# A change to a kernel

A Trainium2 kernel in Tile for eight cores. Each change is traced through the code before it is run; then its result is given, and at the end why.

## The inputs

From the reference program:

~~~python
kernel_name = 'mk_recurrent_d1_jaxref_r2_4894c2'
_drawn_inputs = setup_float32
def setup_float32(seed: int=0):
    np.random.seed(seed)
    _w = jnp.asarray
    def _L0_attn_setup():
        import jax, jax.numpy as jnp
        import numpy as np
        LN_EPS = 1e-05
        key = jax.random.key(0)
        ks = jax.random.split(key, 5)
        B, S, E, H = (4, 512, 512, 16)
        sd = E ** (-0.5)
        return {'x': jax.random.normal(ks[0], (B, S, E), jnp.float32), 'Wq': jax.random.normal(ks[1], (E, E), jnp.float32) * sd, 'Wk': jax.random.normal(ks[2], (E, E), jnp.float32) * sd, 'Wv': jax.random.normal(ks[3], (E, E), jnp.float32) * sd, 'bias_table': jax.random.normal(ks[4], (2 * S - 1, H), jnp.float32) * 0.02, 'ln_gamma': jnp.ones((E,), jnp.float32), 'ln_beta': jnp.zeros((E,), jnp.float32)}
    _L0_attn_in = _L0_attn_setup()
    def _L0_ffn_setup():
        import jax, jax.numpy as jnp
        import numpy as np
        import math
        BETA = 0.9
        THRESHOLD = 1.0
        NUM_STEPS = 5
        ALPHA = 2.0
        @jax.custom_vjp
        def spike_fn(u):
            return (u > 0).astype(u.dtype)
        def _spike_fwd(u):
            return (spike_fn(u), u)
        def _spike_bwd(u, g):
            s = jnp.pi / 2.0 * ALPHA * u
            return (g * (ALPHA / 2.0) / (1.0 + s * s),)
        spike_fn.defvjp(_spike_fwd, _spike_bwd)
        key = jax.random.key(0)
        k1, k2, k3 = jax.random.split(key, 3)
        n_embd = 512
        x = jax.random.normal(k1, (4, 1024, n_embd), dtype=jnp.float32)
        W_fc = jax.random.normal(k2, (4 * n_embd, n_embd), dtype=jnp.float32) / math.sqrt(n_embd)
        W_proj = jax.random.normal(k3, (n_embd, 4 * n_embd), dtype=jnp.float32) / math.sqrt(4 * n_embd)
        return {'x': x, 'W_fc': W_fc, 'W_proj': W_proj}
    _L0_ffn_in = _L0_ffn_setup()
    _d = {'L0_attn_x': _L0_attn_in['x'], 'L0_attn_Wq': _L0_attn_in['Wq'], 'L0_attn_Wk': _L0_attn_in['Wk'], 'L0_attn_Wv': _L0_attn_in['Wv'], 'L0_attn_bias_table': _L0_attn_in['bias_table'], 'L0_attn_ln_gamma': _L0_attn_in['ln_gamma'], 'L0_attn_ln_beta': _L0_attn_in['ln_beta'], 'L0_ffn_W_fc': _L0_ffn_in['W_fc'], 'L0_ffn_W_proj': _L0_ffn_in['W_proj']}
    _x0 = _d['L0_attn_x']
    _d['L0_attn_x'] = jax.random.normal(jax.random.fold_in(jax.random.key(0), 1), (8, 1024, 512), dtype=_x0.dtype)
    del _x0
    return _d
def setup_float32(seed=0):
    import zlib
    import numpy as np
    out = dict(_drawn_inputs(seed))
    spreads = {'L0_attn_ln_gamma': (1.0, 0.2), 'L0_attn_ln_beta': (0.0, 0.1)}
    factors = {'L0_attn_Wq': 6.036, 'L0_attn_Wk': 5.863}
    for name, (base, spread) in spreads.items():
        noise = np.random.default_rng([zlib.crc32(name.encode()), seed]).standard_normal(out[name].shape)
        drawn = base * np.exp(spread * noise) if base else spread * noise
        out[name] = jnp.asarray(drawn.astype(out[name].dtype))
    for name, factor in factors.items():
        out[name] = (out[name] * factor).astype(out[name].dtype)
    return out
def setup_inputs():
    return {k: jnp.asarray(v).astype(jnp.bfloat16) for k, v in setup_float32(0).items()}
~~~

## The kernel

This version passes the check below.

~~~python
import numpy as np
import concourse.bass as bass
import concourse.tile as tile
from concourse import mybir
from concourse.masks import make_identity
BF = mybir.dt.bfloat16
F32 = mybir.dt.float32
AF = mybir.ActivationFunctionType
ALU = mybir.AluOpType
PSUM = bass.MemoryType.PSUM
DRAM = bass.MemoryType.DRAM
S, E, H, D, F = 1024, 512, 16, 32, 2048
NB, EK, FT = 8, 4, 16
SCALE = E ** -0.5
LN_EPS = 1e-5
SHIFT = 4.0
XW = 1152
TABW = 1280
def input_shard_spec():
    return {"L0_attn_x": (("core_a", "core_b", "hbm"), None, None)}
def _spike_count(y):
    mem = np.float32(0.0)
    count = 0
    for _ in range(5):
        reset = np.float32(1.0) if mem - np.float32(1.0) > 0 else np.float32(0.0)
        mem = np.float32(np.float32(np.float32(0.9) * mem) + y) - reset
        count += int(mem - np.float32(1.0) > 0)
    return count
def _spike_thresholds():
    found = []
    for k in range(1, 6):
        lo, hi = np.float32(0.0), np.float32(2.0)
        while np.nextafter(lo, hi) < hi:
            mid = np.float32((lo + hi) / np.float32(2.0))
            if _spike_count(mid) >= k:
                hi = mid
            else:
                lo = mid
        found.append(float(lo))
    return found
def kernel(tc, ins, outs):
    nc = tc.nc
    out = outs[0]
    x_in = ins["L0_attn_x"]
    groups = [list(range(8))]
    thresholds = _spike_thresholds()
    levels = [(k / 5.0) / (1.0 + np.exp(-k / 5.0)) for k in range(1, 6)]
    import contextlib
    with contextlib.ExitStack() as stack:
        pool = lambda name, bufs, **kw: stack.enter_context(tc.tile_pool(name=name, bufs=bufs, **kw))
        const = pool("const", 1)
        raw_pool = pool("raw", 2)
        small = pool("small", 8)
        work = pool("work", 2)
        ppool = pool("p", 18)
        xtoep = pool("xtoep", 2)
        hpool = pool("h", 1)
        gat = pool("gat", 2)
        dram = pool("dram", 1, space=DRAM)
        sc_pool = pool("sc", 2, space=PSUM)
        misc_pool = pool("misc", 2, space=PSUM)
        pv_pool = pool("pv", 2, space=PSUM)
        def misc(shape, dt=F32):
            return misc_pool.tile(shape, dt, name="misc", tag="misc")
        ident = const.tile([128, 128], BF, name="ident")
        make_identity(nc, ident[:])
        negone = const.tile([128, 128], BF, name="negone")
        nc.vector.memset(negone[:], -1.0)
        blk = const.tile([128, 128], BF, name="blk")
        nc.vector.memset(blk[:], 0.0)
        for j in range(4):
            nc.vector.memset(blk[32 * j:32 * j + 32, 32 * j:32 * j + 32], 1.0)
        expo = const.tile([128, 1], F32, name="expo")
        nc.gpsimd.memset(expo[:], 0.5)
        nexpo = const.tile([128, 1], F32, name="nexpo")
        nc.gpsimd.memset(nexpo[:], -0.5)
        x_sb = const.tile([128, NB, E], BF, name="x_sb")
        for t in range(NB):
            nc.sync.dma_start(out=x_sb[:, t, :], in_=x_in[0, t * 128:(t + 1) * 128, :])
        def load_raw(w, rows, cols, r0):
            a = rows // 128
            r = raw_pool.tile([128, a, cols], BF, name="raw", tag="raw")
            nc.sync.dma_start(out=r[:], in_=w[r0:r0 + rows, :].rearrange("(a p) c -> p a c", p=128))
            return r
        xnT = const.tile([128, EK, S], BF, name="xnT")
        xnR = hpool.tile([128, EK, S], BF, name="xnR", tag="hT")
        def norm_stats(src):
            st = small.tile([128, 6], F32, name="st", tag="st")
            nc.vector.bn_stats(st[:], src)
            mv = small.tile([128, 2], F32, name="mv", tag="mv")
            nc.vector.bn_aggr(mv[:], st[:])
            rstd = small.tile([128, 1], F32, name="rstd", tag="rstd")
            nc.gpsimd.tensor_scalar(rstd[:], mv[:, 1:2], LN_EPS, None, op0=ALU.add)
            nc.gpsimd.tensor_tensor(rstd[:], rstd[:], nexpo[:], op=ALU.pow)
            return mv, rstd
        for t in range(NB):
            mv, rstd = norm_stats(x_sb[:, t, :])
            xn = work.tile([128, E], BF, name="xn", tag="xn")
            nc.vector.tensor_scalar(xn[:], x_sb[:, t, :], mv[:, 0:1], rstd[:], op0=ALU.subtract, op1=ALU.mult)
            ps = misc([128, EK, 128], BF)
            for e in range(EK):
                nc.tensor.transpose(ps[:, e, :], xn[:, e * 128:(e + 1) * 128], ident[:])
            nc.scalar.copy(xnT[:, :, t * 128:(t + 1) * 128], ps[:])
            for e in range(EK):
                nc.vector.tensor_copy(xnR[:, e, t * 128:(t + 1) * 128], ps[:, e, ::-1])
        WT = {}
        def transpose_qkv(nm, engine):
            w = ins["L0_attn_W" + nm]
            r = load_raw(w, 512, 512, 0)
            if nm == "q":
                wt = const.tile([128, EK, 512], BF, name="wqT")
            else:
                if "kv" not in WT:
                    WT["kv"] = gat.tile([128, 2, EK, 512], BF, name="wkvT", tag="every")
                wt = WT["kv"][:, 0 if nm == "k" else 1]
            WT[nm] = wt
            for a in range(4):
                ps = misc([128, EK, 128], BF)
                for e in range(EK):
                    nc.tensor.transpose(ps[:, e, :], r[:, a, e * 128:(e + 1) * 128], ident[:])
                engine(wt[:, :, a * 128:(a + 1) * 128], ps[:])
        transpose_qkv("k", nc.vector.tensor_copy)
        transpose_qkv("q", nc.vector.tensor_copy)
        transpose_qkv("v", nc.vector.tensor_copy)
        kT = const.tile([128, 4, S], BF, name="kT")
        qT = const.tile([128, 4, S], BF, name="qT")
        kvar = const.tile([128, 4], F32, name="kvar")
        SH = {}
        def proj_k(g):
            for c in range(2):
                ps = misc([128, 512])
                for e in range(EK):
                    nc.tensor.matmul(ps[:], WT["k"][:, e, g * 128:(g + 1) * 128], xnR[:, e, c * 512:(c + 1) * 512],
                                     start=e == 0, stop=e == EK - 1)
                nc.vector.tensor_copy(kT[:, g, c * 512:(c + 1) * 512], ps[:])
            ksq = work.tile([128, S], BF, name="ksq", tag="ksq", bufs=1)
            nc.vector.tensor_tensor(ksq[:], kT[:, g, :], kT[:, g, :], op=ALU.mult)
            ps = misc([128, 512])
            for c in range(2):
                nc.tensor.matmul(ps[:], blk[:], ksq[:, c * 512:(c + 1) * 512], start=c == 0, stop=c == 1)
            nc.vector.tensor_reduce(kvar[:, g:g + 1], ps[:], axis=mybir.AxisListType.X, op=ALU.add)
            nc.vector.tensor_scalar(kvar[:, g:g + 1], kvar[:, g:g + 1], SHIFT * SHIFT / (D * S), None, op0=ALU.mult)
        def proj_q(g, hf):
            cols = slice(hf * 512, hf * 512 + 512)
            ps = misc([128, 512])
            for e in range(EK):
                nc.tensor.matmul(ps[:], WT["q"][:, e, g * 128:(g + 1) * 128], xnT[:, e, cols],
                                 start=e == 0, stop=e == EK - 1)
            nc.vector.tensor_copy(qT[:, g, cols], ps[:])
            qsq = work.tile([128, 512], BF, name="qsq", tag="qsq", bufs=1)
            nc.vector.tensor_tensor(qsq[:], qT[:, g, cols], qT[:, g, cols], op=ALU.mult)
            ps2 = misc([128, 512])
            nc.tensor.matmul(ps2[:], blk[:], qsq[:], start=True, stop=True)
            msq = work.tile([128, 512], F32, name="msq", tag="msq", bufs=1)
            nc.vector.tensor_scalar(msq[:], ps2[:], kvar[:, g:g + 1], None, op0=ALU.mult)
            sh = work.tile([128, 512], BF, name="shift", tag="shift", bufs=4)
            SH[(g, hf)] = sh
            nc.gpsimd.tensor_tensor(sh[:], msq[:], expo[:].broadcast_to([128, 512]), op=ALU.pow)
        V1 = const.tile([128, NB, H, 34], BF, name="V1")
        nc.gpsimd.memset(V1[:, :, :, 32:33], 1.0)
        def proj_v(tb):
            ps = misc([128, 512])
            for e in range(EK):
                nc.tensor.matmul(ps[:], xnR[:, e, tb * 128:(tb + 1) * 128], WT["v"][:, e, :],
                                 start=e == 0, stop=e == EK - 1)
            nc.vector.tensor_copy(V1[:, tb, :, 0:32], ps[:].rearrange("p (h d) -> p h d", d=32))
        VP = []
        def prefix_v():
            Vp = gat.tile([128, NB - 1, E], BF, name="Vp", tag="every")
            VP.append(Vp)
            acc = work.tile([128, E], F32, name="vacc", tag="vacc", bufs=1)
            for i in range(7):
                v = V1[:, i, :, 0:32]
                av = acc[:].rearrange("p (h d) -> p h d", d=32)
                if i == 0:
                    nc.gpsimd.tensor_copy(av, v)
                else:
                    nc.gpsimd.tensor_tensor(av, av, v, op=ALU.add)
                nc.gpsimd.tensor_copy(Vp[:, i, :], acc[:])
        tabd = dram.tile([H, TABW], BF, name="tabd")
        def table():
            rows = 2 * 512 - 1
            tab = work.tile([128, 8, H], BF, name="tab", tag="tab", bufs=1)
            nc.scalar.dma_start(out=tab[:, 0:7, :], in_=ins["L0_attn_bias_table"][0:896, :].rearrange("(a p) h -> p a h", p=128))
            nc.scalar.dma_start(out=tab[0:127, 7, :], in_=ins["L0_attn_bias_table"][896:rows, :])
            ps = misc([128, 8, 128], BF)
            for a in range(8):
                n = 128 if a < 7 else 127
                nc.tensor.transpose(ps[0:H, a, 0:n], tab[0:n, a, :], ident[0:n, 0:n])
            tabT = work.tile([H, TABW], BF, name="tabT", tag="tabT", bufs=1)
            flat = ps[0:H].rearrange("p a c -> p (a c)")
            nc.vector.tensor_copy(tabT[:, 0:rows], flat[:, 0:rows])
            nc.vector.tensor_copy(tabT[:, rows:TABW], flat[:, rows - 1:rows].broadcast_to([H, TABW - rows]))
            nc.scalar.dma_start(out=tabd[:], in_=tabT[:])
        o_sb = const.tile([128, NB, E], BF, name="o_sb")
        started = set()
        def bias_pair(pr):
            ps = misc([128, NB, 2, 32])
            for jj in range(2):
                h = pr * 2 + jj
                xt = xtoep.tile([128, XW], BF, name="xt", tag="xt")
                src = bass.AP(tabd.tensor, tabd.offset + h * TABW, [[1, 128], [1, XW]])
                nc.sync.dma_start(out=xt[:], in_=src)
                for dd in range(0, -8, -1):
                    nb = NB + dd
                    nc.tensor.matmul(ps[:, 0:nb, jj, :], xt[:, (dd + 7) * 128:(dd + 8) * 128], V1[:, -dd:NB, h, 0:32],
                                     start=dd == 0, stop=False)
                nc.tensor.matmul(ps[:, 1:NB, jj, :], xt[:, 1024:1152], VP[0][:, :, h * 32:h * 32 + 32], start=False, stop=True)
            for hf in range(2):
                ov = o_sb[:, hf * 4:hf * 4 + 4, pr * 64:pr * 64 + 64]
                src = ps[:, hf * 4:hf * 4 + 4].rearrange("p s j d -> p s (j d)")
                if (pr, hf) in started:
                    nc.vector.tensor_tensor(ov, ov, src, op=ALU.add)
                else:
                    nc.vector.tensor_copy(ov, src)
                started.add((pr, hf))
        P = {}
        def burst(u, tb):
            hf, g = divmod(u, 4)
            pp = [ppool.tile([128, 2, 512], BF, name="p", tag="p") for _ in range(2)]
            P[(u, tb)] = pp
            sc = [sc_pool.tile([128, 2, 512], F32, name="sc", tag="sc") for _ in range(2)]
            for j in range(4):
                r = slice(32 * j, 32 * j + 32)
                nc.tensor.matmul(sc[j // 2][:, j % 2, :], kT[r, g, tb * 128:(tb + 1) * 128], qT[r, g, hf * 512:hf * 512 + 512],
                                 start=True, stop=False, tile_position=(32 * j, 0))
            for j in range(4):
                r = slice(32 * j, 32 * j + 1)
                nc.tensor.matmul(sc[j // 2][:, j % 2, :], negone[r, :], SH[(g, hf)][r, :],
                                 start=False, stop=True, tile_position=(32 * j, 0))
            for i in range(2):
                nc.scalar.activation(pp[i][:], sc[i][:], AF.Exp, scale=SCALE)
        rsum = const.tile([128, 2, H, 4], F32, name="rsum")
        def pv(u, i):
            hf, g = divmod(u, 4)
            ps = pv_pool.tile([128, 2, 4, 33], F32, name="pv", tag="pv")
            for jj in range(2):
                j = 2 * i + jj
                h = g * 4 + j
                for sb in range(4):
                    for tb in range(NB):
                        nc.tensor.matmul(ps[:, jj, sb, :], P[(u, tb)][i][:, jj, sb * 128:(sb + 1) * 128], V1[:, tb, h, 0:33],
                                         start=tb == 0, stop=tb == NB - 1)
            h0 = g * 4 + 2 * i
            rs = rsum[:, hf, h0:h0 + 2, :]
            nc.vector.tensor_copy(rs, ps[:, :, :, 32])
            rcp = small.tile([128, 2, 4], F32, name="rcp", tag="rcp")
            nc.vector.reciprocal(rcp[:], rs)
            rb = rcp[:].unsqueeze(3).broadcast_to([128, 2, 4, 32])
            ov = o_sb[:, hf * 4:hf * 4 + 4, h0 * 32:h0 * 32 + 64].rearrange("p s (j d) -> p j s d", j=2)
            if (h0 // 2, hf) in started:
                tmp = work.tile([128, 2, 4, 32], F32, name="tmp", tag="tmp")
                nc.vector.tensor_tensor(tmp[:], ps[:, :, :, 0:32], rb, op=ALU.mult)
                nc.gpsimd.tensor_tensor(ov, ov, tmp[:], op=ALU.add)
            else:
                nc.vector.tensor_tensor(ov, ps[:, :, :, 0:32], rb, op=ALU.mult)
            started.add((h0 // 2, hf))
        wfcT = const.tile([128, EK, F], BF, name="wfcT")
        wpT = const.tile([128, FT, E], BF, name="wpT")
        def transpose_fc(q):
            r = load_raw(ins["L0_ffn_W_fc"], 512, 512, q * 512)
            for a in range(4):
                ps = misc([128, EK, 128], BF)
                for e in range(EK):
                    nc.tensor.transpose(ps[:, e, :], r[:, a, e * 128:(e + 1) * 128], ident[:])
                ft = q * 4 + a
                nc.vector.tensor_copy(wfcT[:, :, ft * 128:(ft + 1) * 128], ps[:])
        def transpose_proj(a):
            r = load_raw(ins["L0_ffn_W_proj"], 128, F, a * 128)
            for f4 in range(4):
                ps = misc([128, 4, 128], BF)
                for i in range(4):
                    ft = f4 * 4 + i
                    nc.tensor.transpose(ps[:, i, :], r[:, 0, ft * 128:(ft + 1) * 128], ident[:])
                nc.vector.tensor_copy(wpT[:, f4 * 4:f4 * 4 + 4, a * 128:(a + 1) * 128], ps[:])
        hT = {}
        def fc(hf, ft):
            if ft == 0:
                hT[hf] = hpool.tile([128, FT, 512], BF, name="hT", tag="hT")
            ps = misc([128, 512])
            for e in range(EK):
                nc.tensor.matmul(ps[:], wfcT[:, e, ft * 128:(ft + 1) * 128], xnT[:, e, hf * 512:hf * 512 + 512],
                                 start=e == 0, stop=e == EK - 1)
            u = work.tile([128, 512], BF, name="u", tag="u")
            nc.vector.tensor_scalar(u[:], ps[:], 0.0, None, op0=ALU.max)
            nc.gpsimd.tensor_tensor(hT[hf][:, ft, :], u[:], u[:], op=ALU.mult)
        g_sb = const.tile([128, NB, E], BF, name="g_sb")
        def proj(hf, tt):
            ps = misc([128, 512])
            for ft in range(FT):
                nc.tensor.matmul(ps[:], hT[hf][:, ft, tt * 128:(tt + 1) * 128], wpT[:, ft, :],
                                 start=ft == 0, stop=ft == FT - 1)
            y = work.tile([128, 512], F32, name="y", tag="y")
            nc.vector.tensor_copy(y[:], ps[:])
            gt = g_sb[:, hf * 4 + tt, :]
            nc.vector.tensor_scalar(gt, y[:], thresholds[0], float(levels[0]), op0=ALU.is_gt, op1=ALU.mult)
            for k in range(1, 5):
                lv = work.tile([128, 512], BF, name="lv", tag="lv")
                nc.vector.tensor_scalar(lv[:], y[:], thresholds[k], float(levels[k]), op0=ALU.is_gt, op1=ALU.mult)
                nc.vector.tensor_tensor(gt, gt, lv[:], op=ALU.max)
        gamma = const.tile([128, E], BF, name="gamma")
        beta = const.tile([128, E], BF, name="beta")
        for t, nm in ((gamma, "gamma"), (beta, "beta")):
            p = ins["L0_attn_ln_" + nm]
            nc.scalar.dma_start(out=t[:], in_=p[:].unsqueeze(0).broadcast_to([128, E]))
        attended = set()
        projected = []
        def try_finish():
            while projected and projected[0][0] in attended:
                hf, tt = projected.pop(0)
                finish_tile(hf * 4 + tt)
        def finish_tile(sb):
            fin = gat.tile([128, E], BF, name="fin", tag="fin")
            every = gat.tile([128, 8, E], BF, name="every", tag="every")
            mv, rstd = norm_stats(o_sb[:, sb, :])
            z = work.tile([128, E], BF, name="z", tag="z")
            nc.vector.tensor_scalar(z[:], o_sb[:, sb, :], mv[:, 0:1], rstd[:], op0=ALU.subtract, op1=ALU.mult)
            nc.vector.tensor_tensor(z[:], z[:], gamma[:], op=ALU.mult)
            nc.vector.tensor_tensor(z[:], z[:], beta[:], op=ALU.add)
            nc.vector.tensor_tensor(z[:], z[:], g_sb[:, sb, :], op=ALU.mult)
            nc.vector.tensor_tensor(fin[:], z[:], x_sb[:, sb, :], op=ALU.add)
            with tc.collective(replica_groups=groups, shared_outs=[every[:]], sems=1) as cc:
                (recv,) = cc.sems
                inc = cc.remote_dma_broadcast_einops(every[:], fin[:], remote_sem=recv, repeat="R p e -> S p R e")
                cc.wait_inc(recv, inc, acquire=[every[:]])
            nc.sync.dma_start(out=out[:, sb * 128:(sb + 1) * 128, :].rearrange("r p e -> p r e"), in_=every[:])
        proj_k(0)
        proj_q(0, 0)
        table()
        filler = []
        def add(cost, fn, *a, by=99):
            filler.append((cost, fn, a, by))
        for tb in range(NB):
            add(1.05, proj_v, tb, by=1)
        for g in range(1, 4):
            add(2.5, proj_k, g, by=g)
            add(1.3, proj_q, g, 0, by=g)
        add(0.0, prefix_v)
        for pr in range(8):
            add(1.4, bias_pair, pr, by=pr // 2 + 2)
        for q in range(4):
            add(1.1, transpose_fc, q)
            for ft in range(q * 4, q * 4 + 4):
                add(1.05, fc, 0, ft)
        for a in range(4):
            add(1.1, transpose_proj, a)
        for tt in range(4):
            add(4.2, proj, 0, tt)
        for ft in range(FT):
            add(1.05, fc, 1, ft)
        for tt in range(4):
            add(4.2, proj, 1, tt)
        late = [(1.3, proj_q, (g, 1), 4 + g) for g in range(4)]
        total = sum(f[0] for f in filler) + 5.2
        credit = 0.0
        def emit(i=0):
            nonlocal credit
            c, fn, a, by = filler.pop(i)
            credit -= c
            fn(*a)
            if fn is proj:
                projected.append(a)
            try_finish()
        for u in range(8):
            while any(f[3] <= u for f in filler):
                emit(next(i for i, f in enumerate(filler) if f[3] <= u))
            if u >= 4:
                pass
            for tb in range(NB):
                burst(u, tb)
                if u > 0 and tb in (0, 1):
                    pv(u - 1, tb)
                    if u == 4 and tb == 1:
                        attended.add(0)
                if tb == 4 and u >= 3 and late:
                    filler.insert(0, late.pop(0))
                credit += total / 64.0
                while filler and credit >= filler[0][0]:
                    emit()
        pv(7, 0)
        pv(7, 1)
        while filler:
            emit()
        attended.add(1)
        try_finish()
~~~

## The check

Each version is built for the chip and then run in the instruction-level simulator with its race detector on. The run must end, and the outputs must be finite and agree with the reference within bounds. A version can fail by a data race, a semaphore race, a deadlock, NaN or inf, wrong values, a read of memory that it has not written, or a refusal by the build. The simulator fills memory that was never written with NaN and refuses most reads of bytes that still belong to an earlier tile. Tile gives a tile its slot at its first write; tiles of one tag take their slots in the order in which the code first writes them, while other ready work may be reordered; a deadlock over slots is found when the kernel is built.

## Change 1, to the kernel above

~~~diff
--- before.py
+++ after.py
@@ -1,3 +1,4 @@
+import contextlib
 import numpy as np
 import concourse.bass as bass
 import concourse.tile as tile
@@ -5,6 +6,8 @@
 from concourse.masks import make_identity
 BF = mybir.dt.bfloat16
 F32 = mybir.dt.float32
+I32 = mybir.dt.int32
+U16 = mybir.dt.uint16
 AF = mybir.ActivationFunctionType
 ALU = mybir.AluOpType
 PSUM = bass.MemoryType.PSUM
@@ -14,10 +17,19 @@
 SCALE = E ** -0.5
 LN_EPS = 1e-5
 SHIFT = 4.0
+SUM_LO, SUM_HI = 1e-30, 1e30
 XW = 1152
 TABW = 1280
+MESH = ("core_a", "core_b", "hbm")
 def input_shard_spec():
-    return {"L0_attn_x": (("core_a", "core_b", "hbm"), None, None)}
+    return {
+        "L0_attn_x": (MESH, None, None),
+        "L0_attn_Wq": (("core_a", "core_b"), "hbm"),
+        "L0_attn_Wk": (("core_a", "core_b"), "hbm"),
+        "L0_attn_Wv": (("core_a", "core_b"), "hbm"),
+        "L0_ffn_W_fc": (MESH, None),
+        "L0_ffn_W_proj": (None, MESH),
+    }
 def _spike_count(y):
     mem = np.float32(0.0)
     count = 0
@@ -45,45 +57,69 @@
     groups = [list(range(8))]
     thresholds = _spike_thresholds()
     levels = [(k / 5.0) / (1.0 + np.exp(-k / 5.0)) for k in range(1, 6)]
-    import contextlib
     with contextlib.ExitStack() as stack:
         pool = lambda name, bufs, **kw: stack.enter_context(tc.tile_pool(name=name, bufs=bufs, **kw))
         const = pool("const", 1)
-        raw_pool = pool("raw", 2)
         small = pool("small", 8)
         work = pool("work", 2)
-        ppool = pool("p", 18)
+        ppool = pool("p", 25)
         xtoep = pool("xtoep", 2)
-        hpool = pool("h", 1)
         gat = pool("gat", 2)
         dram = pool("dram", 1, space=DRAM)
-        sc_pool = pool("sc", 2, space=PSUM)
+        sc_pool = pool("sc", 3, space=PSUM)
         misc_pool = pool("misc", 2, space=PSUM)
-        pv_pool = pool("pv", 2, space=PSUM)
         def misc(shape, dt=F32):
             return misc_pool.tile(shape, dt, name="misc", tag="misc")
+        x_sb = const.tile([128, NB, E], BF, name="x_sb")
+        wsh = ppool.tile([128, 3, 256], BF, name="wsh", tag="p")
+        for i, nm in enumerate("kqv"):
+            nc.scalar.dma_start(out=wsh[:, i, :], in_=ins["L0_attn_W" + nm][:, :])
+        for t in range(NB):
+            nc.sync.dma_start(out=x_sb[:, t, :], in_=x_in[0, t * 128:(t + 1) * 128, :])
+        tab = work.tile([128, 8, H], BF, name="tab", tag="tab", bufs=1)
+        rows = 2 * 512 - 1
+        nc.scalar.dma_start(out=tab[:, 0:7, :], in_=ins["L0_attn_bias_table"][0:896, :].rearrange("(a p) h -> p a h", p=128))
+        nc.scalar.dma_start(out=tab[0:127, 7, :], in_=ins["L0_attn_bias_table"][896:rows, :])
+        fsh = ppool.tile([128, 2, 512], BF, name="fsh", tag="p")
+        nc.scalar.dma_start(out=fsh[:], in_=ins["L0_ffn_W_fc"][:, :].rearrange("(i p) c -> p i c", p=128))
+        psh = ppool.tile([128, 4, 256], BF, name="psh", tag="p")
+        nc.scalar.dma_start(out=psh[:], in_=ins["L0_ffn_W_proj"][:, :].rearrange("(a p) c -> p a c", p=128))
+        gamma = const.tile([128, E], BF, name="gamma")
+        beta = const.tile([128, E], BF, name="beta")
+        for t, nm in ((gamma, "gamma"), (beta, "beta")):
+            nc.scalar.dma_start(out=t[:], in_=ins["L0_attn_ln_" + nm][:].unsqueeze(0).broadcast_to([128, E]))
         ident = const.tile([128, 128], BF, name="ident")
         make_identity(nc, ident[:])
+        flip = const.tile([128, 128], BF, name="flip")
+        nc.vector.tensor_copy(flip[:], ident[:, ::-1])
         negone = const.tile([128, 128], BF, name="negone")
         nc.vector.memset(negone[:], -1.0)
         blk = const.tile([128, 128], BF, name="blk")
         nc.vector.memset(blk[:], 0.0)
         for j in range(4):
             nc.vector.memset(blk[32 * j:32 * j + 32, 32 * j:32 * j + 32], 1.0)
-        expo = const.tile([128, 1], F32, name="expo")
-        nc.gpsimd.memset(expo[:], 0.5)
         nexpo = const.tile([128, 1], F32, name="nexpo")
         nc.gpsimd.memset(nexpo[:], -0.5)
-        x_sb = const.tile([128, NB, E], BF, name="x_sb")
-        for t in range(NB):
-            nc.sync.dma_start(out=x_sb[:, t, :], in_=x_in[0, t * 128:(t + 1) * 128, :])
-        def load_raw(w, rows, cols, r0):
-            a = rows // 128
-            r = raw_pool.tile([128, a, cols], BF, name="raw", tag="raw")
-            nc.sync.dma_start(out=r[:], in_=w[r0:r0 + rows, :].rearrange("(a p) c -> p a c", p=128))
-            return r
+        onecol = const.tile([128, 1], BF, name="onecol")
+        nc.vector.memset(onecol[:], 1.0)
+        def gather(dst, src):
+            with tc.collective(replica_groups=groups, shared_outs=[dst[:]], sems=1) as cc:
+                (recv,) = cc.sems
+                inc = cc.remote_dma_broadcast_einops(dst[:], src, remote_sem=recv, repeat="R p f -> S p R f")
+                cc.wait_inc(recv, inc, acquire=[dst[:]])
+        wq_all = gat.tile([128, 8, 768], BF, name="wq_all", tag="big")
+        wmine = ppool.tile([128, 3, 2, 128], BF, name="wmine", tag="p")
+        ps = misc([128, 3, 2, 128], BF)
+        for i in range(3):
+            for j in range(2):
+                nc.tensor.transpose(ps[:, i, j, :], wsh[:, i, j * 128:(j + 1) * 128], ident[:])
+        nc.vector.tensor_copy(wmine[:], ps[:])
+        gather(wq_all, wmine[:].rearrange("p i j c -> p (i j c)"))
+        wview = wq_all[:].rearrange("p (a b) (i j c) -> p a b i j c", b=2, i=3, j=2)
+        def wqkv(nm, g, e):
+            return wview[:, g, e // 2, "kqv".index(nm), e % 2, :]
         xnT = const.tile([128, EK, S], BF, name="xnT")
-        xnR = hpool.tile([128, EK, S], BF, name="xnR", tag="hT")
+        xnR = [ppool.tile([128, 2, 512], BF, name="xnR", tag="p") for _ in range(EK)]
         def norm_stats(src):
             st = small.tile([128, 6], F32, name="st", tag="st")
             nc.vector.bn_stats(st[:], src)
@@ -97,31 +133,15 @@
             mv, rstd = norm_stats(x_sb[:, t, :])
             xn = work.tile([128, E], BF, name="xn", tag="xn")
             nc.vector.tensor_scalar(xn[:], x_sb[:, t, :], mv[:, 0:1], rstd[:], op0=ALU.subtract, op1=ALU.mult)
+            ps = sc_pool.tile([128, EK, 128], F32, name="xr", tag="sc")
+            for e in range(EK):
+                nc.tensor.matmul(ps[:, e, :], xn[:, e * 128:(e + 1) * 128], flip[:], start=e == 0, stop=e == EK - 1)
+            for e in range(EK):
+                nc.scalar.copy(xnR[e][:, t // 4, (t % 4) * 128:(t % 4 + 1) * 128], ps[:, e, :])
             ps = misc([128, EK, 128], BF)
             for e in range(EK):
                 nc.tensor.transpose(ps[:, e, :], xn[:, e * 128:(e + 1) * 128], ident[:])
             nc.scalar.copy(xnT[:, :, t * 128:(t + 1) * 128], ps[:])
-            for e in range(EK):
-                nc.vector.tensor_copy(xnR[:, e, t * 128:(t + 1) * 128], ps[:, e, ::-1])
-        WT = {}
-        def transpose_qkv(nm, engine):
-            w = ins["L0_attn_W" + nm]
-            r = load_raw(w, 512, 512, 0)
-            if nm == "q":
-                wt = const.tile([128, EK, 512], BF, name="wqT")
-            else:
-                if "kv" not in WT:
-                    WT["kv"] = gat.tile([128, 2, EK, 512], BF, name="wkvT", tag="every")
-                wt = WT["kv"][:, 0 if nm == "k" else 1]
-            WT[nm] = wt
-            for a in range(4):
-                ps = misc([128, EK, 128], BF)
-                for e in range(EK):
-                    nc.tensor.transpose(ps[:, e, :], r[:, a, e * 128:(e + 1) * 128], ident[:])
-                engine(wt[:, :, a * 128:(a + 1) * 128], ps[:])
-        transpose_qkv("k", nc.vector.tensor_copy)
-        transpose_qkv("q", nc.vector.tensor_copy)
-        transpose_qkv("v", nc.vector.tensor_copy)
         kT = const.tile([128, 4, S], BF, name="kT")
         qT = const.tile([128, 4, S], BF, name="qT")
         kvar = const.tile([128, 4], F32, name="kvar")
@@ -130,45 +150,46 @@
             for c in range(2):
                 ps = misc([128, 512])
                 for e in range(EK):
-                    nc.tensor.matmul(ps[:], WT["k"][:, e, g * 128:(g + 1) * 128], xnR[:, e, c * 512:(c + 1) * 512],
-                                     start=e == 0, stop=e == EK - 1)
+                    nc.tensor.matmul(ps[:], wqkv("k", g, e), xnR[e][:, c, :], start=e == 0, stop=e == EK - 1)
                 nc.vector.tensor_copy(kT[:, g, c * 512:(c + 1) * 512], ps[:])
-            ksq = work.tile([128, S], BF, name="ksq", tag="ksq", bufs=1)
-            nc.vector.tensor_tensor(ksq[:], kT[:, g, :], kT[:, g, :], op=ALU.mult)
-            ps = misc([128, 512])
-            for c in range(2):
-                nc.tensor.matmul(ps[:], blk[:], ksq[:, c * 512:(c + 1) * 512], start=c == 0, stop=c == 1)
-            nc.vector.tensor_reduce(kvar[:, g:g + 1], ps[:], axis=mybir.AxisListType.X, op=ALU.add)
-            nc.vector.tensor_scalar(kvar[:, g:g + 1], kvar[:, g:g + 1], SHIFT * SHIFT / (D * S), None, op0=ALU.mult)
+            junk = ppool.tile([128, S], BF, name="ksq", tag="p")
+            ss = small.tile([128, 1], F32, name="ss", tag="ss")
+            nc.scalar.activation(junk[:], kT[:, g, :], AF.Square, accum_out=ss[:])
+            ssb = small.tile([128, 1], BF, name="ssb", tag="ssb")
+            nc.vector.tensor_copy(ssb[:], ss[:])
+            ps = misc([128, 1])
+            nc.tensor.matmul(ps[:], blk[:], ssb[:], start=True, stop=True)
+            nc.vector.tensor_scalar(kvar[:, g:g + 1], ps[:], SHIFT * SHIFT / (D * S), None, op0=ALU.mult)
         def proj_q(g, hf):
             cols = slice(hf * 512, hf * 512 + 512)
             ps = misc([128, 512])
             for e in range(EK):
-                nc.tensor.matmul(ps[:], WT["q"][:, e, g * 128:(g + 1) * 128], xnT[:, e, cols],
-                                 start=e == 0, stop=e == EK - 1)
+                nc.tensor.matmul(ps[:], wqkv("q", g, e), xnT[:, e, cols], start=e == 0, stop=e == EK - 1)
             nc.vector.tensor_copy(qT[:, g, cols], ps[:])
             qsq = work.tile([128, 512], BF, name="qsq", tag="qsq", bufs=1)
             nc.vector.tensor_tensor(qsq[:], qT[:, g, cols], qT[:, g, cols], op=ALU.mult)
             ps2 = misc([128, 512])
             nc.tensor.matmul(ps2[:], blk[:], qsq[:], start=True, stop=True)
-            msq = work.tile([128, 512], F32, name="msq", tag="msq", bufs=1)
+            sh = work.tile([128, 512], U16, name="shift", tag="shift", bufs=5)
+            SH[(g, hf)] = sh[:].bitcast(BF)
+            msq = work.tile([128, 512], BF, name="msq", tag="msq", bufs=1)
             nc.vector.tensor_scalar(msq[:], ps2[:], kvar[:, g:g + 1], None, op0=ALU.mult)
-            sh = work.tile([128, 512], BF, name="shift", tag="shift", bufs=4)
-            SH[(g, hf)] = sh
-            nc.gpsimd.tensor_tensor(sh[:], msq[:], expo[:].broadcast_to([128, 512]), op=ALU.pow)
+            half = work.tile([128, 512], U16, name="half", tag="half", bufs=1)
+            nc.vector.tensor_scalar(half[:], msq[:].bitcast(U16), 1, None, op0=ALU.logical_shift_right)
+            nc.vector.tensor_scalar(sh[:], half[:], float(0x1FBD), None, op0=ALU.add)
         V1 = const.tile([128, NB, H, 34], BF, name="V1")
         nc.gpsimd.memset(V1[:, :, :, 32:33], 1.0)
         def proj_v(tb):
             ps = misc([128, 512])
             for e in range(EK):
-                nc.tensor.matmul(ps[:], xnR[:, e, tb * 128:(tb + 1) * 128], WT["v"][:, e, :],
-                                 start=e == 0, stop=e == EK - 1)
+                nc.tensor.matmul(ps[:].rearrange("p (a c) -> p a c", a=4), xnR[e][:, tb // 4, (tb % 4) * 128:(tb % 4 + 1) * 128],
+                                 wview[:, :, e // 2, 2, e % 2, :], start=e == 0, stop=e == EK - 1)
             nc.vector.tensor_copy(V1[:, tb, :, 0:32], ps[:].rearrange("p (h d) -> p h d", d=32))
         VP = []
         def prefix_v():
-            Vp = gat.tile([128, NB - 1, E], BF, name="Vp", tag="every")
+            Vp = gat.tile([128, NB - 1, E], BF, name="Vp", tag="big")
             VP.append(Vp)
-            acc = work.tile([128, E], F32, name="vacc", tag="vacc", bufs=1)
+            acc = ppool.tile([128, E], F32, name="vacc", tag="p")
             for i in range(7):
                 v = V1[:, i, :, 0:32]
                 av = acc[:].rearrange("p (h d) -> p h d", d=32)
@@ -179,10 +200,6 @@
                 nc.gpsimd.tensor_copy(Vp[:, i, :], acc[:])
         tabd = dram.tile([H, TABW], BF, name="tabd")
         def table():
-            rows = 2 * 512 - 1
-            tab = work.tile([128, 8, H], BF, name="tab", tag="tab", bufs=1)
-            nc.scalar.dma_start(out=tab[:, 0:7, :], in_=ins["L0_attn_bias_table"][0:896, :].rearrange("(a p) h -> p a h", p=128))
-            nc.scalar.dma_start(out=tab[0:127, 7, :], in_=ins["L0_attn_bias_table"][896:rows, :])
             ps = misc([128, 8, 128], BF)
             for a in range(8):
                 n = 128 if a < 7 else 127
@@ -191,9 +208,27 @@
             flat = ps[0:H].rearrange("p a c -> p (a c)")
             nc.vector.tensor_copy(tabT[:, 0:rows], flat[:, 0:rows])
             nc.vector.tensor_copy(tabT[:, rows:TABW], flat[:, rows - 1:rows].broadcast_to([H, TABW - rows]))
-            nc.scalar.dma_start(out=tabd[:], in_=tabT[:])
+            nc.sync.dma_start(out=tabd[:], in_=tabT[:])
+        wfcT = const.tile([128, 8, EK * 256], BF, name="wfcT")
+        wpT = const.tile([128, 8, 2 * E], BF, name="wpT")
+        def share_fc():
+            mine = ppool.tile([128, EK, 2, 128], BF, name="fmine", tag="p")
+            for i in range(2):
+                ps = misc([128, EK, 128], BF)
+                for e in range(EK):
+                    nc.tensor.transpose(ps[:, e, :], fsh[:, i, e * 128:(e + 1) * 128], ident[:])
+                nc.vector.tensor_copy(mine[:, :, i, :], ps[:])
+            gather(wfcT, mine[:].rearrange("p e i c -> p (e i c)"))
+        def share_proj():
+            mine = ppool.tile([128, 2, 4, 128], BF, name="pmine", tag="p")
+            for i in range(2):
+                ps = misc([128, 4, 128], BF)
+                for a in range(4):
+                    nc.tensor.transpose(ps[:, a, :], psh[:, a, i * 128:(i + 1) * 128], ident[:])
+                nc.vector.tensor_copy(mine[:, i, :, :], ps[:])
+            gather(wpT, mine[:].rearrange("p i a c -> p (i a c)"))
+        o_bias = const.tile([128, NB, E], BF, name="o_bias")
         o_sb = const.tile([128, NB, E], BF, name="o_sb")
-        started = set()
         def bias_pair(pr):
             ps = misc([128, NB, 2, 32])
             for jj in range(2):
@@ -206,14 +241,7 @@
                     nc.tensor.matmul(ps[:, 0:nb, jj, :], xt[:, (dd + 7) * 128:(dd + 8) * 128], V1[:, -dd:NB, h, 0:32],
                                      start=dd == 0, stop=False)
                 nc.tensor.matmul(ps[:, 1:NB, jj, :], xt[:, 1024:1152], VP[0][:, :, h * 32:h * 32 + 32], start=False, stop=True)
-            for hf in range(2):
-                ov = o_sb[:, hf * 4:hf * 4 + 4, pr * 64:pr * 64 + 64]
-                src = ps[:, hf * 4:hf * 4 + 4].rearrange("p s j d -> p s (j d)")
-                if (pr, hf) in started:
-                    nc.vector.tensor_tensor(ov, ov, src, op=ALU.add)
-                else:
-                    nc.vector.tensor_copy(ov, src)
-                started.add((pr, hf))
+            nc.vector.tensor_copy(o_bias[:, :, pr * 64:pr * 64 + 64], ps[:].rearrange("p s j d -> p s (j d)"))
         P = {}
         def burst(u, tb):
             hf, g = divmod(u, 4)
@@ -233,10 +261,9 @@
         rsum = const.tile([128, 2, H, 4], F32, name="rsum")
         def pv(u, i):
             hf, g = divmod(u, 4)
-            ps = pv_pool.tile([128, 2, 4, 33], F32, name="pv", tag="pv")
+            ps = misc([128, 2, 4, 33])
             for jj in range(2):
-                j = 2 * i + jj
-                h = g * 4 + j
+                h = g * 4 + 2 * i + jj
                 for sb in range(4):
                     for tb in range(NB):
                         nc.tensor.matmul(ps[:, jj, sb, :], P[(u, tb)][i][:, jj, sb * 128:(sb + 1) * 128], V1[:, tb, h, 0:33],
@@ -247,133 +274,138 @@
             rcp = small.tile([128, 2, 4], F32, name="rcp", tag="rcp")
             nc.vector.reciprocal(rcp[:], rs)
             rb = rcp[:].unsqueeze(3).broadcast_to([128, 2, 4, 32])
-            ov = o_sb[:, hf * 4:hf * 4 + 4, h0 * 32:h0 * 32 + 64].rearrange("p s (j d) -> p j s d", j=2)
-            if (h0 // 2, hf) in started:
-                tmp = work.tile([128, 2, 4, 32], F32, name="tmp", tag="tmp")
-                nc.vector.tensor_tensor(tmp[:], ps[:, :, :, 0:32], rb, op=ALU.mult)
-                nc.gpsimd.tensor_tensor(ov, ov, tmp[:], op=ALU.add)
-            else:
-                nc.vector.tensor_tensor(ov, ps[:, :, :, 0:32], rb, op=ALU.mult)
-            started.add((h0 // 2, hf))
-        wfcT = const.tile([128, EK, F], BF, name="wfcT")
-        wpT = const.tile([128, FT, E], BF, name="wpT")
-        def transpose_fc(q):
-            r = load_raw(ins["L0_ffn_W_fc"], 512, 512, q * 512)
-            for a in range(4):
-                ps = misc([128, EK, 128], BF)
-                for e in range(EK):
-                    nc.tensor.transpose(ps[:, e, :], r[:, a, e * 128:(e + 1) * 128], ident[:])
-                ft = q * 4 + a
-                nc.vector.tensor_copy(wfcT[:, :, ft * 128:(ft + 1) * 128], ps[:])
-        def transpose_proj(a):
-            r = load_raw(ins["L0_ffn_W_proj"], 128, F, a * 128)
-            for f4 in range(4):
-                ps = misc([128, 4, 128], BF)
-                for i in range(4):
-                    ft = f4 * 4 + i
-                    nc.tensor.transpose(ps[:, i, :], r[:, 0, ft * 128:(ft + 1) * 128], ident[:])
-                nc.vector.tensor_copy(wpT[:, f4 * 4:f4 * 4 + 4, a * 128:(a + 1) * 128], ps[:])
+            sl = (slice(None), slice(hf * 4, hf * 4 + 4), slice(h0 * 32, h0 * 32 + 64))
+            ov = o_sb[sl].rearrange("p s (j d) -> p j s d", j=2)
+            bv = o_bias[sl].rearrange("p s (j d) -> p j s d", j=2)
+            tmp = work.tile([128, 2, 4, 32], F32, name="tmp", tag="tmp")
+            nc.vector.tensor_tensor(tmp[:], ps[:, :, :, 0:32], rb, op=ALU.mult)
+            nc.gpsimd.tensor_tensor(ov, bv, tmp[:], op=ALU.add)
         hT = {}
         def fc(hf, ft):
-            if ft == 0:
-                hT[hf] = hpool.tile([128, FT, 512], BF, name="hT", tag="hT")
+            if ft % 2 == 0:
+                hT[(hf, ft // 2)] = ppool.tile([128, 2, 512], BF, name="hT", tag="p")
             ps = misc([128, 512])
             for e in range(EK):
-                nc.tensor.matmul(ps[:], wfcT[:, e, ft * 128:(ft + 1) * 128], xnT[:, e, hf * 512:hf * 512 + 512],
-                                 start=e == 0, stop=e == EK - 1)
+                nc.tensor.matmul(ps[:], wfcT[:, ft // 2, e * 256 + (ft % 2) * 128:e * 256 + (ft % 2) * 128 + 128],
+                                 xnT[:, e, hf * 512:hf * 512 + 512], start=e == 0, stop=e == EK - 1)
             u = work.tile([128, 512], BF, name="u", tag="u")
             nc.vector.tensor_scalar(u[:], ps[:], 0.0, None, op0=ALU.max)
-            nc.gpsimd.tensor_tensor(hT[hf][:, ft, :], u[:], u[:], op=ALU.mult)
-        g_sb = const.tile([128, NB, E], BF, name="g_sb")
+            nc.gpsimd.tensor_tensor(hT[(hf, ft // 2)][:, ft % 2, :], u[:], u[:], op=ALU.mult)
+        G = {}
         def proj(hf, tt):
             ps = misc([128, 512])
             for ft in range(FT):
-                nc.tensor.matmul(ps[:], hT[hf][:, ft, tt * 128:(tt + 1) * 128], wpT[:, ft, :],
-                                 start=ft == 0, stop=ft == FT - 1)
-            y = work.tile([128, 512], F32, name="y", tag="y")
+                nc.tensor.matmul(ps[:], hT[(hf, ft // 2)][:, ft % 2, tt * 128:(tt + 1) * 128],
+                                 wpT[:, ft // 2, (ft % 2) * E:(ft % 2 + 1) * E], start=ft == 0, stop=ft == FT - 1)
+            y = ppool.tile([128, 512], F32, name="y", tag="p")
             nc.vector.tensor_copy(y[:], ps[:])
-            gt = g_sb[:, hf * 4 + tt, :]
-            nc.vector.tensor_scalar(gt, y[:], thresholds[0], float(levels[0]), op0=ALU.is_gt, op1=ALU.mult)
+            gt = work.tile([128, E], BF, name="g", tag="g", bufs=4)
+            G[hf * 4 + tt] = gt
+            nc.vector.tensor_scalar(gt[:], y[:], thresholds[0], float(levels[0]), op0=ALU.is_gt, op1=ALU.mult)
             for k in range(1, 5):
                 lv = work.tile([128, 512], BF, name="lv", tag="lv")
                 nc.vector.tensor_scalar(lv[:], y[:], thresholds[k], float(levels[k]), op0=ALU.is_gt, op1=ALU.mult)
-                nc.vector.tensor_tensor(gt, gt, lv[:], op=ALU.max)
-        gamma = const.tile([128, E], BF, name="gamma")
-        beta = const.tile([128, E], BF, name="beta")
-        for t, nm in ((gamma, "gamma"), (beta, "beta")):
-            p = ins["L0_attn_ln_" + nm]
-            nc.scalar.dma_start(out=t[:], in_=p[:].unsqueeze(0).broadcast_to([128, E]))
-        attended = set()
-        projected = []
-        def try_finish():
-            while projected and projected[0][0] in attended:
-                hf, tt = projected.pop(0)
-                finish_tile(hf * 4 + tt)
-        def finish_tile(sb):
-            fin = gat.tile([128, E], BF, name="fin", tag="fin")
-            every = gat.tile([128, 8, E], BF, name="every", tag="every")
+                nc.vector.tensor_tensor(gt[:], gt[:], lv[:], op=ALU.max)
+        def normed(sb):
             mv, rstd = norm_stats(o_sb[:, sb, :])
-            z = work.tile([128, E], BF, name="z", tag="z")
+            z = work.tile([128, E], BF, name="z", tag="z", bufs=3)
             nc.vector.tensor_scalar(z[:], o_sb[:, sb, :], mv[:, 0:1], rstd[:], op0=ALU.subtract, op1=ALU.mult)
             nc.vector.tensor_tensor(z[:], z[:], gamma[:], op=ALU.mult)
             nc.vector.tensor_tensor(z[:], z[:], beta[:], op=ALU.add)
-            nc.vector.tensor_tensor(z[:], z[:], g_sb[:, sb, :], op=ALU.mult)
+            return z
+        def finish(sb, z):
+            fin = gat.tile([128, E], BF, name="fin", tag="fin")
+            every = gat.tile([128, 8, E], BF, name="every", tag="big")
+            nc.vector.tensor_tensor(z[:], z[:], G[sb][:], op=ALU.mult)
             nc.vector.tensor_tensor(fin[:], z[:], x_sb[:, sb, :], op=ALU.add)
-            with tc.collective(replica_groups=groups, shared_outs=[every[:]], sems=1) as cc:
-                (recv,) = cc.sems
-                inc = cc.remote_dma_broadcast_einops(every[:], fin[:], remote_sem=recv, repeat="R p e -> S p R e")
-                cc.wait_inc(recv, inc, acquire=[every[:]])
+            gather(every, fin[:])
             nc.sync.dma_start(out=out[:, sb * 128:(sb + 1) * 128, :].rearrange("r p e -> p r e"), in_=every[:])
+        def check_sums():
+            ok = work.tile([128, 128], F32, name="ok", tag="ok", bufs=1)
+            rs = rsum[:].rearrange("p a h s -> p (a h s)")
+            nc.vector.tensor_scalar(ok[:], rs, SUM_LO, None, op0=ALU.is_ge)
+            nc.vector.scalar_tensor_tensor(ok[:], rs, SUM_HI, ok[:], op0=ALU.is_le, op1=ALU.mult)
+            low = small.tile([128, 1], BF, name="low", tag="low", bufs=1)
+            nc.vector.tensor_reduce(low[:], ok[:], axis=mybir.AxisListType.X, op=ALU.min)
+            ps = misc([1, 1])
+            nc.tensor.matmul(ps[:], low[:], onecol[:], start=True, stop=True)
+            flag = small.tile([1, 1], I32, name="flag", tag="flag", bufs=1)
+            nc.vector.tensor_copy(flag[:], ps[:])
+            return flag
+        def true_max_attention():
+            with tc.For_i(0, NB, 1) as sb:
+                qs = work.tile([128, 4, 128], BF, name="qs", tag="qsq", bufs=1)
+                nc.vector.tensor_copy(qs[:], qT[:, :, bass.ds(sb * 128, 128)])
+                slots = [ppool.tile([128, 2, 512], BF, name="slow_p", tag="p") for _ in range(4)]
+                for h in range(H):
+                    g, j = divmod(h, 4)
+                    r = slice(32 * j, 32 * j + 32)
+                    sc = sc_pool.tile([128, 2, 512], F32, name="sc", tag="sc")
+                    for c in range(2):
+                        nc.tensor.matmul(sc[:, c, :], qs[r, g, :], kT[r, g, c * 512:(c + 1) * 512],
+                                         start=True, stop=True, tile_position=(32 * j, 0))
+                    mx = small.tile([128, 1], F32, name="mx", tag="mx")
+                    nc.vector.tensor_reduce(mx[:], sc[:].rearrange("p a c -> p (a c)"), axis=mybir.AxisListType.X, op=ALU.max)
+                    nc.vector.tensor_scalar(mx[:], mx[:], -SCALE, None, op0=ALU.mult)
+                    p, pT = slots[h % 2], slots[2 + h % 2]
+                    nc.scalar.activation(p[:], sc[:], AF.Exp, scale=SCALE, bias=mx[:])
+                    for c in range(2):
+                        ps = misc([128, 4, 128], BF)
+                        for i in range(4):
+                            nc.tensor.transpose(ps[:, i, :], p[:, c, i * 128:(i + 1) * 128], ident[:])
+                        nc.vector.tensor_copy(pT[:, c, :], ps[:].rearrange("p i c -> p (i c)"))
+                    ps = misc([128, 33])
+                    for tb in range(NB):
+                        nc.tensor.matmul(ps[:], pT[:, tb // 4, (tb % 4) * 128:(tb % 4 + 1) * 128], V1[:, tb, h, 0:33],
+                                         start=tb == 0, stop=tb == NB - 1)
+                    rc = small.tile([128, 1], F32, name="rc", tag="rc")
+                    nc.vector.reciprocal(rc[:], ps[:, 32:33])
+                    sl = (slice(None), bass.ds(sb, 1), slice(h * 32, h * 32 + 32))
+                    nc.vector.scalar_tensor_tensor(o_sb[sl].rearrange("p s d -> p (s d)"), ps[:, 0:32], rc[:],
+                                                   o_bias[sl].rearrange("p s d -> p (s d)"), op0=ALU.mult, op1=ALU.add)
         proj_k(0)
         proj_q(0, 0)
         table()
+        share_fc()
+        share_proj()
         filler = []
         def add(cost, fn, *a, by=99):
             filler.append((cost, fn, a, by))
         for tb in range(NB):
             add(1.05, proj_v, tb, by=1)
-        for g in range(1, 4):
+        add(2.5, proj_k, 1, by=1)
+        add(1.3, proj_q, 1, 0, by=1)
+        add(0.0, prefix_v, by=1)
+        add(1.8, bias_pair, 0, by=1)
+        add(1.8, bias_pair, 1, by=1)
+        for g in range(2, 4):
             add(2.5, proj_k, g, by=g)
             add(1.3, proj_q, g, 0, by=g)
-        add(0.0, prefix_v)
-        for pr in range(8):
-            add(1.4, bias_pair, pr, by=pr // 2 + 2)
-        for q in range(4):
-            add(1.1, transpose_fc, q)
-            for ft in range(q * 4, q * 4 + 4):
+            add(1.8, bias_pair, 2 * g - 2, by=g)
+            add(1.8, bias_pair, 2 * g - 1, by=g)
+        add(1.3, proj_q, 0, 1, by=4)
+        add(1.8, bias_pair, 6, by=4)
+        add(1.8, bias_pair, 7, by=4)
+        for g in range(1, 4):
+            add(1.3, proj_q, g, 1, by=4 + g)
+            for ft in range(g * 4 - 4, g * 4):
                 add(1.05, fc, 0, ft)
-        for a in range(4):
-            add(1.1, transpose_proj, a)
-        for tt in range(4):
-            add(4.2, proj, 0, tt)
-        for ft in range(FT):
-            add(1.05, fc, 1, ft)
-        for tt in range(4):
-            add(4.2, proj, 1, tt)
-        late = [(1.3, proj_q, (g, 1), 4 + g) for g in range(4)]
-        total = sum(f[0] for f in filler) + 5.2
+        for ft in range(12, 16):
+            add(1.05, fc, 0, ft)
+        total = sum(f[0] for f in filler)
         credit = 0.0
         def emit(i=0):
             nonlocal credit
             c, fn, a, by = filler.pop(i)
             credit -= c
             fn(*a)
-            if fn is proj:
-                projected.append(a)
-            try_finish()
         for u in range(8):
             while any(f[3] <= u for f in filler):
                 emit(next(i for i, f in enumerate(filler) if f[3] <= u))
-            if u >= 4:
-                pass
             for tb in range(NB):
                 burst(u, tb)
                 if u > 0 and tb in (0, 1):
                     pv(u - 1, tb)
-                    if u == 4 and tb == 1:
-                        attended.add(0)
-                if tb == 4 and u >= 3 and late:
-                    filler.insert(0, late.pop(0))
                 credit += total / 64.0
                 while filler and credit >= filler[0][0]:
                     emit()
@@ -381,5 +413,17 @@
         pv(7, 1)
         while filler:
             emit()
-        attended.add(1)
-        try_finish()
+        flag = check_sums()
+        proj(0, 0)
+        good = nc.values_load(flag[0:1, 0:1], min_val=0, max_val=128)
+        with tc.If(good < 128):
+            true_max_attention()
+        z = normed(0)
+        for sb in range(NB):
+            if sb:
+                z = normed(sb)
+                if sb == 4:
+                    for ft in range(FT):
+                        fc(1, ft)
+                proj(sb // 4, sb % 4)
+            finish(sb, z)
~~~

### Trace

1. The diff in order.
 - Imports, `SUM_LO/HI`, and a shard spec that now splits Wq/Wk/Wv, W_fc and W_proj.
 - Pools: `raw`, `h` and `pv` removed; `p` 18 to 25, `sc` 2 to 3.
 - Loads into `wsh`, `fsh`, `psh` (tag `p`), `tab`, gamma and beta moved to the top.
 - `flip`, `onecol`, `gather`; `wq_all` on tag `big`.
 - `xnR` becomes four `p` tiles filled through a flip matmul in an `sc` tile.
 - `proj_k` uses Square with `accum_out`; `proj_q` takes a square root on uint16 bits.
 - `wfcT`/`wpT` become [128,8,1024], filled by gathers.
 - `o_bias` is split from `o_sb`; `pv` moves to `misc`; `hT`, `y` and `vacc` move to `p`; `G` has four slots.
 - `check_sums`, a conditional slow path with a loop, new filler lists and a new tail.

2. Shards and gathered layout. Wq per core is [128,256]: the row block is rank//2, the column half rank%2. `nc.tensor.transpose(ps[:, i, j, :], wsh[:, i, j * 128:(j + 1) * 128], ident[:])` gives input features on partitions and output rows in the free dim. `wview[:, g, e // 2, i, e % 2, :]` with g=3, e=1 reads rank 6, j=1: output rows 384..511, inputs 128..255, as wanted.
 W_fc: rank r holds rows 256r..; `fc` with ft=5 reads rank 2 at `e*256+128`, matching mine[p,e,i,c].
 W_proj: rank r holds columns 256r..; `wpT[:, 2, 512:1024]` for ft=5 is i=1 with a=0..3. All three agree.

3. Does the flip reproduce `ps[:, e, ::-1]`? flip[k,c]=1 for k=127-c, so the product is xn[127-c, e]; one nonzero term per sum is exact. Four matmuls share one 2 KiB bank with `start=e == 0`. The Trainium skill's PSUM page states that the first such matmul clears the bits of the whole bank and that later matmuls overwrite where the bit is clear. Disjoint columns make e=1..3 overwrite, so no stale sum enters.

4. PSUM space: `sc` holds 4096 B, two banks, times 3 is six; `misc` at 2 KiB times 2 is two. Eight banks, all used. `pv` takes 2·4·33·4 = 1056 B and fits. No function keeps two `misc` tiles whose release needs a third: `proj_q` copies ps out before ps2, and `pv` releases after its own reads. The row tiles in `burst` land on four different banks.

5. SBUF bytes. const: six 8192 tiles 49152, V1 8704, wfcT+wpT 32768, gamma+beta 2048, four 256 B squares 1024, rsum 512, small columns 96: 94304. `p` 25·2048 = 51200. gat 2·12288 + 2048 = 26624. xtoep 4608. work: xn 2048, tab 256, qsq 1024, shift 5120, msq and half 2048, tabT 2560, tmp 2048, u 2048, g 4096, lv 2048, z 3072, ok 512: 26880. small about 2112. Total 205728 against about 208 KiB, so about 7 KiB remain.

6. Can tag `p` deadlock with 25 slots? Startup: wsh, fsh, psh, wmine, xnR×4 is eight, then ksq, fmine and pmine, each released by work already written. Round u=0: 16 P tiles plus four xnR is 20. At burst(1,0): 22, with vacc or ksq transient; pv(0,0) then frees eight. At burst(2,0) xnR may still be live: 22 again.
 For hT: the filler total is 56.2, credit 0.878 per burst. At u=7 credit has reached 49.2. Costs through fc(0,8) sum to 48.85, so at most five hT tiles live: 16+2+5 = 23. After burst(7,7), 16 P plus eight hT is 24. Tail: hT(0) is finished by proj(0,3) before fc(1,*) takes eight. The slow path adds four to eight. No cycle.

7. Other tags. `shift` with five: the sixth tile, (1,1), needs only SH(0,0) released by round u=0, whereas its cost position is near burst 42. `big`: wq_all, Vp, then every; wq_all's last reader is proj_q(3,1) and Vp's is bias_pair 7, both ahead of finish(0). `g`: proj(sb) precedes finish(sb), four slots suffice.

8. Is `o_bias` written before pv reads it? pv(0,*) at u=1 reads pairs 0,1 (`by=1`, after proj_v and prefix_v in the list). pv(1) needs 2,3 (`by=2`); pv(2) needs 4,5 (`by=3`); pv(3) needs 6,7 (`by=4`). Rounds u=5..7 and the pv(7,*) calls after them reread these. Every read follows its write.

9. New sqrt. `msq` bf16 is viewed as U16, shifted by 1, then 0x1FBD is added. For 1.0: 0x3F80>>1 = 0x1FC0, sum 0x3F7D, about 0.99. The sum is below 2^24, hence exact in the fp32 ALU, and the Trainium skill's scalar-operands page says a uint16 stream is zero-extended for shifts. The result is bitcast back to bf16 for the matmul. A shift error of a few percent is common to numerator and denominator, since all t share one row value, so softmax does not change.

10. `proj_k`: `accum_out=ss[:]` is fp32, then bf16, then blk sums 32 rows; kvar is scaled as before. bf16 rounding again alters only the common shift. The moving operand [128,1] matches blk's 128 partitions.

11. Are the sums inside 1e-30..1e30? Score sigma is about 6·5.9·sqrt(32)·0.044, near 9; the shift is near 35, and the row maximum around 3σ gives sums near e^-8 to a few units. A far larger row still stays above e^-69. So `ok` is all 1, `low` is 1, the sum is 128 and the If body is skipped. rsum is complete: hf 2 × 16 heads × 4 = 128 columns, all written by 16 pv calls.

12. Legality in check and slow path. `tensor_reduce` with op min writes bf16: it selects 0 or 1 and accumulates nothing, although the builder's check is unseen. `flag` int32 in [1,1] is read by values_load with max 128. In the loop each head has its own `sc` tile, `rc` and `mx` are written before use, and `scalar_tensor_tensor` takes one PSUM tensor. GpSimd touches only SBUF in the new code, tmp, o_bias, u and vacc among it. No illegal operand appears.

13. Gathers. Each has its own `sems=1` and `acquire=[dst[:]]`, in the form `finish_tile` used; readers of wq_all, wfcT and wpT come after the wait in program order. The source tiles wmine, fmine and pmine are reads of the collective like fin. The internals of the collective are left out. No increment is shared between two gathers on the printed lines.

14. Weighing. Slots, banks, bytes, layouts and first writes all close. The riskiest new access is `gather` into wq_all and the const weights, closed by `cc.wait_inc(recv, inc, acquire=[dst[:]])`; next is the build of the conditional loop and of the bf16 min. The forecast is a pass, with some residue on a build refusal.

Verdict before the run: it passes the check (chance of passing: 76 in 100).

### Result

The version passed the check.

## Why change 1 passed

A near version deadlocked:

~~~text
concourse.bass_interp.DeadlockException: Deadlock detected!
Tile ps__3100 (needed by I-3079, BassTileConditionalBlock from kernel.py::411) is waiting for a slot of tag 'p' of pool 'p' (bufs=25); only 8 of that tag's slots are held (by hT_2157, hT_2202, hT_2429, hT_2474, hT_2559, hT_2760, hT_2805, hT_2850), but this control-flow block can't start until as many are free as its body uses.
If the tiles on a line above must be live at the same time, raise bufs= for their tag or give some of them another tag.
Core 0, ins I-3623, InstBNStats from kernel.py::122 deadlocked waiting for instruction I-3126, InstTensorScalarPtr from kernel.py::356 to complete in instruction I-3623
[cut]
~~~

From that version to this one (the hunks that bear on the fault; 7 others are left out):

~~~diff
--- before.py
+++ after.py
@@ -329,4 +337,5 @@
                 qs = work.tile([128, 4, 128], BF, name="qs", tag="qsq", bufs=1)
                 nc.vector.tensor_copy(qs[:], qT[:, :, bass.ds(sb * 128, 128)])
+                slots = [ppool.tile([128, 2, 512], BF, name="slow_p", tag="p") for _ in range(4)]
                 for h in range(H):
                     g, j = divmod(h, 4)
@@ -339,7 +348,6 @@
                     nc.vector.tensor_reduce(mx[:], sc[:].rearrange("p a c -> p (a c)"), axis=mybir.AxisListType.X, op=ALU.max)
                     nc.vector.tensor_scalar(mx[:], mx[:], -SCALE, None, op0=ALU.mult)
-                    p = ppool.tile([128, 2, 512], BF, name="ps_", tag="p")
+                    p, pT = slots[h % 2], slots[2 + h % 2]
                     nc.scalar.activation(p[:], sc[:], AF.Exp, scale=SCALE, bias=mx[:])
-                    pT = ppool.tile([128, 2, 512], BF, name="pT", tag="p")
                     for c in range(2):
                         ps = misc([128, 4, 128], BF)
~~~

The place where it could most easily have broken is the conditional block. `proj(0, 0)` stands before `with tc.If(good < 128):`, and `proj(0, 1)` to `proj(0, 3)` stand after it and take their `misc` tiles after those of its body, so the eight `hT` tiles of the first half (16 feature blocks, two per tile) outlive the block. The message states the deciding rule: a control-flow block "can't start until as many are free as its body uses". Eight held of 25 leave 17 free.

The near version wrote `p = ppool.tile(...)` and `pT = ppool.tile(...)` inside `for h in range(H):`, 32 tiles of tag `p` in the body. The body's computed need is not printed; it exceeds 17, likely all 25. The block waits for `hT` slots, which only the later projections release. The message names those eight holders and the waiting tile `ps__3100`.

Here `slots = [ppool.tile([128, 2, 512], BF, name="slow_p", tag="p") for _ in range(4)]` and `p, pT = slots[h % 2], slots[2 + h % 2]` make the body need four. Eight plus four is 12; with the `y` of `proj(0, 0)`, at most 13 of 25. The `InstBNStats` line is likely the norm after the block waiting for an `o_sb` write inside it. Whether the block's arm was taken is not printed.

On a chip. No chip run of this version is shown, and a pass in the simulator leaves that open.

The trace in hindsight. Step 6 decided it: hT(0) is live until `proj(0,3)`, and "The slow path adds four to eight" gives 12 to 16 of 25; the body takes four, so the count is 12. It did not state that a control-flow block which makes all its tiles of a tag in its own body must find its whole need free before it starts, which is the rule that sank the near version.

Recounts hold: 205728 bytes, filler total 56.2, 48.85 through `fc(0, 8)`, eight PSUM banks, 0x3F7D.

Step 2 rested on an unprinted rank order, step 12 on an unseen builder check of the bf16 min, step 13 on collective internals and step 11 on estimated sums. The pass settles the first three for the checker. It does not show whether the arm in step 11 was skipped, since a correct slow path would also pass.

To carry over. When a change adds a conditional or loop block that uses only its own tiles of a shared tag, count the tiles its body uses against the slots left free by tiles that are written before the block and still read after it. A tile made inside an unrolled loop of the body counts towards that need each time, likely up to the tag's slots.
